# A change to a kernel

A Trainium2 kernel in raw Bass. Each change is traced through the code before it is run; then its result is given, and at the end why.

## The inputs

From the reference program:

~~~python
kernel_name = 'mk_gnn_resnorm_d2_gnn_r16_a52e92'
~~~

The reference program's inputs, by name, type and shape:

~~~text
x: float32 [3125, 256]
src: int32 [103125]
dst: int32 [103125]
edge_weight: float32 [103125]
L0_gnn_W1: float32 [256, 256]
L0_gnn_b1: float32 [256]
L0_gnn_W2: float32 [256, 256]
L0_gnn_b2: float32 [256]
L1_gnn_Wl1: float32 [256, 256]
L1_gnn_Wr1: float32 [256, 256]
L1_gnn_att1: float32 [4, 64]
L1_gnn_b1: float32 [256]
L1_gnn_Wl2: float32 [256, 256]
L1_gnn_Wr2: float32 [256, 256]
L1_gnn_att2: float32 [1, 256]
L1_gnn_b2: float32 [256]
~~~

## The kernel

This version passes the check below. Parts that the changes do not touch are left out, as marked.

~~~python
from contextlib import ExitStack
import numpy as np
import concourse.bass as bass
from concourse import mybir
from concourse.alu_op_type import AluOpType as ALU
ACT = mybir.ActivationFunctionType
AX = mybir.AxisListType
F32 = mybir.dt.float32
F32R = mybir.dt.float32r
BF16 = mybir.dt.bfloat16
I32 = mybir.dt.int32
TN = 125
CH = 256
GR = 5
GPT = TN // GR
BLK = 32
ROW = 256
KP = 17
# ... lines 19 to 32 stand in the diff
    def raised(self, by):
        self.value += by
        return (self, self.value)
class Queues:
    def __init__(self, sem):
        self.lists = {n: [] for n in ("sync", "tensor", "vector", "scalar", "gpsimd")}
        self.done = {n: Counter(sem(f"{n}_done")) for n in ("tensor", "vector", "scalar", "gpsimd")}
    def put(self, engine, fn, after=(), counter=None, by=1):
        token = counter.raised(by) if counter else None
        self.lists[engine].append((fn, [a for a in after if a], counter, by))
        return token
    def pe(self, fn, after=(), last=False):
        return self.put("tensor", fn, after, self.done["tensor"] if last else None)
    def dve(self, fn, after=()):
        return self.put("vector", fn, after, self.done["vector"])
    def act(self, fn, after=()):
        return self.put("scalar", fn, after, self.done["scalar"])
    def pool(self, fn, after=()):
        return self.put("gpsimd", fn, after, self.done["gpsimd"])
    def dma(self, counter, out, in_, after=(), engine="sync"):
        return self.put(engine, lambda e: e.dma_start(out, in_), after, counter, 16)
    def emit(self, engine, e):
        seen = {}
        for fn, after, counter, by in self.lists[engine]:
            for c, value in after:
                if seen.get(c, 0) < value:
                    e.wait_ge(c.handle, value)
                    seen[c] = value
# ... lines 61 to 67 left out
def reach(E, N):
    degree = max(E / N, 1.0)
# ... lines 70 to 73 left out
        for half in range(2):
# ... lines 75 to 88 left out
    NJ = NT // 5
    p = np.arange(128, dtype=np.float32)[:, None]
    R = 5 * KP
# ... lines 92 to 108 left out
    sh, order = np.zeros((128, R), np.float32), np.zeros((128, R), np.float32)
# ... lines 110 to 116 left out
    s2, hm = np.zeros((128, 2 * KP), np.float32), np.zeros((128, 4), np.float32)
# ... lines 118 to 133 left out
    return np.ascontiguousarray(np.concatenate(list(parts.values()), axis=1).astype(np.float32)), where
def gnn_program(nc, A, NT, E, where):
    NJ = NT // 5
    N = NT * TN
    R = 5 * KP
    NROW = NT * KP
    NB = A["first"].shape[1]
    CW = A["dsort"].shape[1] - 1
    NP = NT * KP
    SC = NT * TN
# ... lines 144 to 147 left out
    Q = Queues(sem)
    cnt = lambda name: Counter(sem(name))
# ... lines 150 to 157 left out
    PS = [ctx.enter_context(nc.psum_tensor(f"bank{i}", [128, 512], F32)) for i in range(8)]
    CON = sb("con", [128, A["const"].shape[1]])
    K = lambda name, p=128: CON[0:p, where[name][0]:where[name][1]]
    IOTA = K("iota")[:, 0:TN + 1]
    IDN = K("ident")
# ... lines 163 to 174 left out
    LAST = sb("last", [128, NJ, 2, R])
# ... lines 176 to 181 left out
    t_con = Q.dma(d_con, CON[:], A["const"])
    def loaded(counter, out, in_, after=(), engine="sync"):
        return Q.dma(counter, out, in_, after, engine)
    gcn = ExitStack()
    sg = lambda name, shape, dt=F32: gcn.enter_context(nc.sbuf_tensor(name, shape, dt))
    HP = [sg(f"hp{i}", [TN, NT, CH]) for i in range(2)]
    RING = sg("ring", [128, NRING, SC])
    FLD = sg("fld", [128, NJ, 2, 3, TN])
    early = HP[1][:].rearrange("p t c -> p (t c)")
    GSD = early[:, 0:2 * ROW * NJ].bitcast(I32).rearrange("p (j c) -> p j c", j=NJ)
    GEW = early[:, 2 * ROW * NJ:3 * ROW * NJ].rearrange("p (j c) -> p j c", j=NJ)
    TSD = early[0:R, 3 * ROW * NJ:5 * ROW * NJ].bitcast(I32).rearrange("p (j c) -> p j c", j=NJ)
    XST = [sg(f"xst{i}", [TN, CH]) for i in range(3)]
    OHW = 12
    OHS = sg("ohs", [128, OHW, 2, TN + 1])
    W1S = sg("w1s", [128, 2, CH])
    CNT = sg("cnt", [TN, NJ])
    CNB = sg("cnb", [TN, NJ])
    STF = sg("stf", [TN, NJ])
    STI = sg("sti", [TN, NJ], I32)
    IXF = sg("ixf", [R, NJ])
    IXI = sg("ixi", [R, NJ], I32)
    GF = [sg(f"gf{i}", [TN, ROW]) for i in range(6)]
    KS = [[sg(f"ks{i}_{j}", [TN, ROW]) for i in range(3)] for j in range(2)]
    DEG = sg("deg", [TN, NJ, GR])
    VAL = sg("val", [TN, NJ])
    DGR = sg("dgr", [NT, TN])
    DG = [sg(f"dg{i}", [TN, NT]) for i in range(3)]
    HT = [sg(f"ht{i}", [128, 2, TN]) for i in range(2)]
    ZB = [sg(f"zb{i}", [TN, CH]) for i in range(4)]
    XL = [sg(f"xl{i}", [TN, CH + 4]) for i in range(2)]
    SMALL = [sg(f"small{i}", [TN, 16]) for i in range(2)]
    XRS = [sg(f"xrs{i}", [TN, 2 * CH]) for i in range(2)]
    PF = [XRS[i // 2][0:R, (i % 2) * CH:(i % 2 + 1) * CH] for i in range(4)] + [sg(f"pf{i}", [R, ROW]) for i in range(4, 7)]
    PB = sg("pb", [R, ROW], BF16)
    PM = sg("pm", [R, 772], BF16)
    LF = sg("lf", [R, NJ, ROW])
    FL = [sg(f"fl{i}", [R, NJ]) for i in range(5)]
    CS = sg("cs", [R, NJ, 2])
    CSB = sg("csb", [4, NROW, 2])
    VALT = sg("valt", [R, 2 * NJ])
    CSP = sg("csp", [R, NJ, 2])
    STAT = sg("stat", [128, 4])
    SUMS = sg("sums", [1, 8])
    DSI = RING[:, 1, SC - CW - 1:SC].bitcast(I32)
# ... lines 227 to 300 stand in the diff
    t_w2 = loaded(d_w2, W2S[:], A["W2"].rearrange("(k p) n -> p k n", p=128))
    for l in range(2):
        loaded(d_wl, WL[l][:, :, 0:CH], A[f"Wl{l + 1}"].rearrange("(k p) n -> p k n", p=128))
        t_wl = loaded(d_wl, WR[l][:, :, 0:CH], A[f"Wr{l + 1}"].rearrange("(k p) n -> p k n", p=128))
        loaded(d_at, ATB[l][:], A[f"att{l + 1}"].broadcast_to([128, CH]))
        t_at = loaded(d_at, ATC[l][:], A[f"att{l + 1}c"])
    t_fld = [None] * NJ
    t_deg = [None] * NJ
    t_ksfree = [None, None]
# ... lines 310 to 328 stand in the diff
        for r in range(GR):
            t_deg[j] = Q.dve(lambda e, r=r: e.scalar_tensor_tensor(GF[2][:] if r % 2 else GF[3][:], drel[:], float(r), eww[:], op0=ALU.is_equal, op1=ALU.mult, accum_out=DEG[:, j, r:r + 1]), [t6, t_deg[j]])
        t_fields.append(t_deg[j])
# ... lines 332 to 340 stand in the diff
    ROWS_AT = [LG + 2 * jj for jj in range(NJ)]
    build_banks = (0, 1, 2)
    t_bank = [None] * 3
    t_oh = [None] * OHW
    ring_free = [[] for _ in range(NRING)]
    t_at_tile = [None] * NT
    quart = [(q * 4, min(4, GPT - q * 4)) for q in range((GPT + 3) // 4)]
    slot_no = [0]
    bank_no = [0]
    d_ad = [cnt(f"d_ad{i}") for i in range(NRING)]
    def build_quartet(t, q):
        g0, ng = quart[q]
        bk = bank_no[0] % 3
        bank_no[0] += 1
        bank = PS[build_banks[bk]]
        for gi in range(ng):
            g = t * GPT + g0 + gi
            j, p = g // TN, g % TN
            for half in range(2):
                o = slot_no[0] % OHW
                slot_no[0] += 1
                put = Q.pool if half and (t not in ROWS_AT or q < 3) else Q.dve
                t1 = put(lambda e, j=j, p=p, half=half, o=o: e.tensor_scalar(OHS[:, o, 0, :], IOTA, FLD[:, j, half, 0, p:p + 1], None, op0=ALU.is_equal), [t_fld[j], t_oh[o], t_uns])
                t2 = Q.dve(lambda e, j=j, p=p, half=half, o=o: e.tensor_scalar(OHS[:, o, 1, :], IOTA, FLD[:, j, half, 1, p:p + 1], FLD[:, j, half, 2, p:p + 1], op0=ALU.is_equal, op1=ALU.mult), [t_fld[j], t_oh[o], t_uns])
                tm = Q.pe(lambda e, gi=gi, half=half, o=o, bank=bank: e.matmul(bank[0:TN, gi * TN:(gi + 1) * TN], OHS[:, o, 0, 0:TN], OHS[:, o, 1, 0:TN], start=(half == 0), stop=(half == 1)), [t1, t2, t_bank[bk]], last=True)
                t_oh[o] = tm
# ... lines 367 to 373 stand in the diff
    def apply_part(t, s0, s1, layer, acc, first_after):
        bank = PS[3 + acc]
        tm = None
        for s in range(s0, s1):
            tm = Q.pe(lambda e, s=s: e.matmul(bank[0:TN, 0:CH], RING[0:TN, t % NRING, s * TN:(s + 1) * TN], HP[layer][:, s, :], start=(s == 0), stop=(s == NT - 1)), [t_hp[layer][s]] + first_after, last=(s == NT - 1))
        return tm
    t_z = [None] * 4
    t_ht = [None, None]
    t_pt = [None]
    t_pm = [None]
    def post1_vec(t, tm, acc):
        z, h = ZB[0], ZB[1]
        t1 = Q.dve(lambda e: e.tensor_tensor(z[:], PS[3 + acc][0:TN, 0:CH], HP[0][:, t, :], op=ALU.add), [tm, t_z[0]])
        t_acc[acc] = t1
        t2 = Q.dve(lambda e: e.scalar_tensor_tensor(z[:], z[:], DIS[:, t:t + 1], BB[0][:], op0=ALU.mult, op1=ALU.add), [t1, t_b])
        t3 = Q.dve(lambda e: e.scalar_tensor_tensor(h[:], z[:], 0.01, z[:], op0=ALU.mult, op1=ALU.max), [t2, t_z[1]])
        t_z[0] = t3
        return t3
    def transposes(src, t_src, k):
        for c in range(2):
            tp = Q.pe(lambda e, c=c: e.matmul(PS[5][:, c * TN:(c + 1) * TN], src[:, c * 128:(c + 1) * 128], IDN[0:TN, 0:TN], start=True, stop=True, is_transpose=True), [t_src, t_pt[0]], last=(c == 1))
        te = Q.act(lambda e: e.activation(HT[k][:], PS[5][:, 0:2 * TN].rearrange("p (k n) -> p k n", k=2), ACT.Copy), [tp, t_ht[k]])
        t_pt[0] = te
        return tp, te
    def post1_mm(t, te, k):
        for c in range(2):
            tm = Q.pe(lambda e, c=c: e.matmul(PS[6][0:TN, 0:CH], HT[k][:, c, :], W2S[:, c, :], start=(c == 0), stop=(c == 1)), [te, t_w2, t_pm[0]], last=(c == 1))
        t_ht[k] = tm
        tv = Q.act(lambda e: e.activation(HP[1][:, t, :], PS[6][0:TN, 0:CH], ACT.Copy, scale=DIS[:, t:t + 1]), [tm] + early_read)
        t_pm[0] = tv
        t_hp[1][t] = tv
    def dis_chain():
        d_deg = cnt("d_deg")
        tw = Q.dma(d_deg, DEGD.rearrange("(j p r) -> p j r", j=NJ, p=TN), DEG[:], list(t_deg))
        tr = Q.dma(d_deg, DGR[:], DEGD.rearrange("(t n) -> t n", t=NT), [tw])
        tp = Q.pe(lambda e: e.matmul(PS[7][0:TN, 0:NT], DGR[:], IDN[0:NT, 0:NT], start=True, stop=True, is_transpose=True), [tr, t_fldfree[0]], last=True)
        t1 = Q.dve(lambda e: e.tensor_scalar(DG[0][:], PS[7][0:TN, 0:NT], 1.0, None, op0=ALU.add), [tp])
        t_fldfree[0] = t1
        t2 = Q.dve(lambda e: e.tensor_scalar(DG[1][:], DG[0][:], 0.0, None, op0=ALU.is_gt), [t1])
        t3 = Q.dve(lambda e: e.tensor_tensor(DG[2][:], DG[0][:], DG[1][:], op=ALU.mult), [t2])
        t4 = Q.dve(lambda e: e.scalar_tensor_tensor(DG[0][:], DG[1][:], -1.0, DG[2][:], op0=ALU.mult, op1=ALU.add), [t3])
        t5 = Q.dve(lambda e: e.tensor_scalar(DG[2][:], DG[0][:], 1.0, None, op0=ALU.add), [t4])
        t6 = Q.act(lambda e: e.activation(DG[0][:], DG[2][:], ACT.Sqrt), [t5])
        t7 = Q.dve(lambda e: e.reciprocal(DG[2][:], DG[0][:]), [t6])
        t8 = Q.dve(lambda e: e.tensor_tensor(DIS[:], DG[2][:], DG[1][:], op=ALU.mult), [t7])
        for t in range(NT):
            t_hp[0][t] = Q.act(lambda e, t=t: e.activation(HP[0][:, t, :], HP[0][:, t, :], ACT.Copy, scale=DIS[:, t:t + 1]), [t8, t_raw[t]])
# ... lines 421 to 424 left out
    def rows_of_tiles(jj):
        src, dst = TSD[:, jj, 0:ROW], TSD[:, jj, ROW:2 * ROW]
        df, sf, dl, eq, p1, p2, ge = (x[:, :] for x in PF)
        a = t_pfree[0] + [t_pad]
        t1 = Q.pool(lambda e: e.tensor_copy(df, dst), [t_tsd[jj]] + a)
        t2 = Q.pool(lambda e: e.tensor_copy(sf, src), a)
        t3 = Q.pool(lambda e: e.tensor_scalar(dl, df, K("v125", R)[:, jj:jj + 1], None, op0=ALU.subtract), [t1, t_con])
        t4 = Q.pool(lambda e: e.tensor_tensor(ge[:, 0:ROW - 1], df[:, 1:ROW], df[:, 0:ROW - 1], op=ALU.subtract))
        t5 = Q.pool(lambda e: e.tensor_scalar(p1, df, df[:, 0:1], BIG, op0=ALU.is_equal, op1=ALU.mult))
        t6 = Q.pool(lambda e: e.tensor_scalar(p2, df, df[:, ROW - 1:ROW], BIG, op0=ALU.is_equal, op1=ALU.mult))
        t7 = Q.pool(lambda e: e.tensor_scalar(PB[:], dl, K("win", R), None, op0=ALU.subtract), [t3])
        t8 = Q.pool(lambda e: e.tensor_scalar(eq[:, 0:ROW - 1], ge[:, 0:ROW - 1], 0.0, BIG, op0=ALU.is_equal, op1=ALU.mult), [t4])
# ... lines 437 to 442 left out
        for half in range(2):
# ... lines 444 to 447 left out
        for half in range(2):
# ... lines 449 to 451 left out
        for half in range(2):
# ... lines 453 to 457 left out
        t_fldfree[0] = te2
# ... lines 459 to 461 left out
    def chains_of_rows():
        tp = Q.pe(lambda e: e.matmul(PS[7][0:R, 0:NJ], K("sh85", R), FL[0][:], start=True, stop=True), [t_row[-1], t_fldfree[0]], last=True)
        t1 = Q.dve(lambda e: e.tensor_scalar(FL[2][:], PS[7][0:R, 0:NJ], K("k16", R), None, op0=ALU.add), [tp])
        t2 = Q.dve(lambda e: e.tensor_tensor(FL[3][:], FL[0][:], FL[1][:], op=ALU.is_equal))
        t3 = Q.dve(lambda e: e.tensor_tensor(FL[4][:], FL[2][:], FL[1][:], op=ALU.is_equal), [t1])
        t4 = Q.dve(lambda e: e.tensor_scalar(CS[:, :, 0], FL[3][:], 1.0, BIG, op0=ALU.subtract, op1=ALU.mult), [t2])
        t5 = Q.dve(lambda e: e.tensor_scalar(CS[:, :, 1], FL[4][:], 1.0, BIG, op0=ALU.subtract, op1=ALU.mult), [t3])
        t6 = Q.dve(lambda e: e.tensor_scalar(LF[:, :, ROW - 1], FL[4][:], -1.0, 1.0, op0=ALU.mult, op1=ALU.add), [t3])
        d_cs = cnt("d_cs")
        tq = Q.pe(lambda e: e.matmul(PS[7][0:R, 0:2 * NJ], K("order", R), CS[:].rearrange("p j c -> p (j c)"), start=True, stop=True), [t4, t5, t1], last=True)
        t5b = Q.dve(lambda e: e.tensor_copy(CSP[:].rearrange("p j c -> p (j c)"), PS[7][0:R, 0:2 * NJ]), [tq])
        tw = Q.dma(d_cs, CSD.rearrange("j p c -> p j c"), CSP[:], [t5b])
        tr = Q.dma(d_cs, CSB[:].rearrange("p n c -> p (n c)"), CSD.rearrange("(o j) p c -> o (j p c)", o=1).broadcast_to([4, 2 * NROW]), [tw])
        t_fldfree[0] = t5b
        for jj in range(NJ):
            for half in range(2):
                tq = Q.pe(lambda e, jj=jj, half=half: e.matmul(PS[7][:, half * R:(half + 1) * R], LF[:, jj, half * 128:(half + 1) * 128], IDN[0:R, 0:R], start=True, stop=True, is_transpose=True), [t6, t_fldfree[0]], last=(half == 1))
            t_fldfree[0] = Q.dve(lambda e, jj=jj: e.tensor_copy(LAST[:, jj, :, :], PS[7][:, 0:2 * R].rearrange("p (h n) -> p h n", h=2)), [tq])
        t7 = Q.dve(lambda e: e.memset(CRF[:, 0:1], -BIG))
        t8 = Q.dve(lambda e: e.tensor_copy(CRF[:, 1:1 + NROW], CSB[:, :, 1]), [tr])
        t9 = Q.dve(lambda e: e.tensor_tensor(ARV[:], CSB[:, :, 0], CSB[:, :, 1], op=ALU.add), [tr])
        t10 = Q.dve(lambda e: e.tensor_tensor(AFW[:], CSB[:, :, 0], CRF[:, 0:NROW], op=ALU.add), [t7, t8])
        return t10
    def verdict():
        t1 = Q.dve(lambda e: e.tensor_reduce(STAT[0:TN, 0:1], VAL[:], axis=AX.X, op=ALU.add), [t_fields[-1], t_stat])
        t2 = Q.dve(lambda e: e.tensor_reduce(STAT[0:R, 1:2], VALT[:], axis=AX.X, op=ALU.add), t_pfree[1])
        tp = Q.pe(lambda e: e.matmul(PS[7][0:1, 0:3], K("ones"), STAT[:, 0:3], start=True, stop=True), [t1, t2, t_uns, t_fldfree[0]], last=True)
        t3 = Q.dve(lambda e: e.tensor_scalar(SUMS[:, 0:2], PS[7][0:1, 0:2], float(E), None, op0=ALU.not_equal), [tp])
        t4 = Q.dve(lambda e: e.tensor_scalar(SUMS[:, 2:3], PS[7][0:1, 2:3], 0.0, None, op0=ALU.not_equal))
        t5 = Q.dve(lambda e: e.tensor_reduce(SUMS[:, 4:5], SUMS[:, 0:3], axis=AX.X, op=ALU.max), [t3, t4])
        t_fldfree[0] = t4
        return Q.dve(lambda e: e.tensor_copy(FLAG[:, 0:1], SUMS[:, 4:5]), [t5])
    def attention_weights():
        prev = []
        for l in range(2):
            H = HS[l]
            t0 = Q.dve(lambda e, l=l: e.memset(AZ[l][:], 0.0))
            for half in range(2):
                if H == 1:
                    t = Q.dve(lambda e, l=l, half=half: e.tensor_scalar(AZ[l][:, half, 4:5], ATC[l][:, half:half + 1], 0.4, None, op0=ALU.mult), [t0, t_at])
                else:
                    t = Q.dve(lambda e, l=l, half=half: e.tensor_scalar(AZ[l][:, half, 4 + 10 * half:4 + 10 * half + 6:5], K("mb"), ATC[l][:, half:half + 1], 0.4, op0=ALU.mult, op1=ALU.mult), [t0, t_at, t_con])
            for W in (WL[l], WR[l]):
                at = ATB[l][:].unsqueeze(1).broadcast_to([128, 2, CH])
                t1 = Q.dve(lambda e, W=W, at=at: e.tensor_tensor(ATW[0][:], W[:, :, 0:CH], at, op=ALU.mult), [t_wl, t_at] + prev)
                t2 = Q.dve(lambda e, H=H: e.tensor_reduce(ATR[:, :, 0:H], ATW[0][:].rearrange("p k (h c) -> p k h c", h=H), axis=AX.X, op=ALU.add), [t1] + prev)
                t3 = Q.dve(lambda e, W=W, H=H: e.tensor_scalar(W[:, :, CH:CH + H], ATR[:, :, 0:H], 0.6, None, op0=ALU.mult), [t2])
                prev = [t3]
            t4 = Q.dve(lambda e, l=l: e.tensor_scalar(ATB[l][:], ATB[l][:], 0.4, None, op0=ALU.mult), prev)
            prev = [t4, t]
        return prev
# ... lines 513 to 525 stand in the diff
    parts = [round(i * NT / len(quart)) for i in range(len(quart) + 1)]
    for it in range(NT + LG + 2):
        ta = it - LG
# ... lines 529 to 534 stand in the diff
                t_z[1], t_te = transposes(ZB[1], t_h, ta % 2)
            if q == 5 and ta - 1 in last1:
                post1_mm(ta - 1, t_te, ta % 2)
            if 0 <= ta < NT:
                tm = apply_part(ta, parts[q], parts[q + 1], 0, ta % 2, [t_at_tile[ta], t_acc[ta % 2]])
        if it < NT:
            r = it % NRING
            stored[r] = Q.dma(d_ad[r], AD[it], RING[0:TN, r, :], [t_at_tile[it]])
# ... lines 543 to 555 stand in the diff
            columns_of_tiles(ROWS_AT.index(it - 1), *rows)
        if it == ROWS_AT[-1] + 2:
            early_read.append(t_row[-1])
            t_chain = chains_of_rows()
            t_flag = verdict()
    order = list(range(NT - NRING, NT)) + list(range(NT - NRING))
    slot = {t: t % NRING for t in order[:NRING]}
    for i in range(NRING, NT):
        slot[order[i]] = slot[order[i - NRING]]
    t_in = {t: t_at_tile[t] for t in order[:NRING]}
# ... lines 566 to 572 stand in the diff
    t_xro = [{}, {}]
    t_xl, t_xrs = [None, None], [None, None]
    def norm(y, t_y, yc, out, sm, t_sum, free, sq):
        t1 = Q.dve(lambda e: e.tensor_scalar(sm[:, 1:2], sm[:, 0:1], -1.0 / CH, None, op0=ALU.mult), [t_sum])
        t2 = Q.dve(lambda e: e.tensor_scalar(yc, y, sm[:, 1:2], None, op0=ALU.add), [t1, t_y])
        t3 = Q.act(lambda e: e.activation(sq, yc, ACT.Square, accum_out=sm[:, 2:3]), [t2])
        t4 = Q.dve(lambda e: e.tensor_scalar(sm[:, 3:4], sm[:, 2:3], 1.0 / CH, EPS, op0=ALU.mult, op1=ALU.add), [t3])
        t5 = Q.act(lambda e: e.activation(sm[:, 4:5], sm[:, 3:4], ACT.Sqrt), [t4])
        t6 = Q.dve(lambda e: e.reciprocal(sm[:, 5:6], sm[:, 4:5]), [t5])
        return Q.dve(lambda e: e.tensor_scalar(out, yc, sm[:, 5:6], None, op0=ALU.mult), [t6] + free)
    def post2_vec(i, t, tm):
        acc, b = i % 2, i % 3
        sm = SMALL[i % 2]
        z, y, yc, x1 = (ZB[k][:] for k in range(4))
        tl = t_xs[i]
        t1 = Q.dve(lambda e: e.tensor_tensor(z, PS[3 + acc][0:TN, 0:CH], HP[1][:, t, :], op=ALU.add), [tm, t_z[0]])
        t_acc[acc] = t1
        t2 = Q.dve(lambda e: e.scalar_tensor_tensor(y, z, DIS[:, t:t + 1], BB[1][:], op0=ALU.mult, op1=ALU.add), [t1, t_z[1]])
        t3 = Q.dve(lambda e: e.scalar_tensor_tensor(z, y, 1.0, XST[b][:], op0=ALU.mult, op1=ALU.add, accum_out=sm[:, 0:1]), [t2, tl, t_sm[i % 2]])
        t_xsfree[b] = t3
        t4 = norm(z, t3, yc, x1, sm, t3, [t_z[3], t_x1read[0]], y)
# ... lines 594 to 597 left out
    def tables(l, t, k, t_ht_ready, HTk, M1, M2, XLk, XRk, free1, free2, w, cols):
        H = HS[l]
        for c in range(2):
            tm1 = Q.pe(lambda e, c=c: e.matmul(M1[0:TN, 0:CH + H], HTk[:, c, :], WL[l][:, c, :], start=(c == 0), stop=(c == 1)), [t_ht_ready] + t_attw + free1, last=(c == 1))
        ta = Q.act(lambda e: e.activation(XLk[:, 0:CH + H], M1[0:TN, 0:CH + H], ACT.Copy), [tm1, t_xl[k]] + t_lsf[k])
        td = Q.dma(d_tab[l][k], TAB[l][t * TN:(t + 1) * TN, :], XLk[:, 0:CH + H], [ta])
        t_xl[k] = td
        t_tab[l].append(td)
        yield ta
        for c in range(2):
            tm2 = Q.pe(lambda e, c=c: e.matmul(M2[0:TN, 0:CH + H], HTk[:, c, :], WR[l][:, c, :], start=(c == 0), stop=(c == 1)), free2, last=(c == 1))
        t_ht[k] = tm2
        th = Q.act(lambda e: e.activation(XRk[:, 0:CH].bitcast(F32R), M2[0:TN, 0:CH], ACT.Copy), [tm2, t_xrs[k]])
        th2 = Q.act(lambda e: e.activation(ARN[l][:, t, :], M2[0:TN, CH:CH + H], ACT.Copy))
        yield th2
        tl = Q.dve(lambda e: e.tensor_tensor(XRk[:, CH:2 * CH].bitcast(F32R), M2[0:TN, 0:CH], XRk[:, 0:CH], op=ALU.subtract), [th2])
# ... lines 614 to 616 left out
        t1 = Q.dve(lambda e: e.tensor_tensor(w[0], M2[0:TN, 0:CH], XLk[:, 0:CH], op=ALU.add), [ta] + cols)
        t2 = Q.dve(lambda e: e.tensor_tensor(LSF[l][:, t, :], M2[0:TN, CH:CH + H], XLk[:, CH:CH + H], op=ALU.add))
        yield t2
        ta2 = Q.act(lambda e: e.activation(w[1], w[0], ACT.Abs), [t1] + cols)
        t3 = Q.dve(lambda e: e.tensor_tensor(w[0], w[1], ATB[l][0:TN, :], op=ALU.mult), [ta2])
        t4 = Q.dve(lambda e: e.tensor_reduce(w[2][:, 0:H], w[0].rearrange("p (h c) -> p h c", h=H), axis=AX.X, op=ALU.add), [t3] + cols)
        t5 = Q.dve(lambda e: e.tensor_tensor(LSF[l][:, t, :], LSF[l][:, t, :], w[2][:, 0:H], op=ALU.add), [t4, t2])
# ... lines 624 to 631 left out
    prev = None
# ... lines 633 to 738 left out
    def attention(l, tab_ready, xr_ready):
# ... lines 740 to 804 left out
        def logits(c):
# ... lines 806 to 817 left out
            if n == NCH - 1:
                tl = linear(t, t * KP + KP - 1)
                for a in range(2):
                    tm = Q.pe(lambda e, a=a: e.matmul(bank[:, a * 128:(a + 1) * 128], ALB[:, a, :], IDN, start=False, stop=(a == 1), is_transpose=True, skip_group_check=True), [tl], last=(a == 1))
                t_alb[0] = tm
            return tm
        def softmax_rows(t, tl, it):
# ... lines 825 to 827 left out
            bank = PS[LBK[b]]
# ... lines 829 to 832 left out
            def s1():
                t1 = Q.dve(lambda e: e.tensor_tensor_scan(F1[:], F[:, 0:ROW], Lrow, -BIG, op0=ALU.add, op1=ALU.max), [tl, t_m3[t], st1[0]])
                t2 = Q.dve(lambda e: e.tensor_tensor_scan(F2[:, ::-1], F[:, ROW:0:-1], F1[:, ::-1], -BIG, op0=ALU.add, op1=ALU.max), [t1, st1[0]])
                st["g"] = t2
                st["sg"] = Q.dve(lambda e: e.tensor_tensor(SGM[:].rearrange("p (x k) -> p x k", x=2), S2.rearrange("p (x k) -> p x k", x=2), F2[:, 0:ROW:ROW - 1].unsqueeze(2).broadcast_to([128, 2, KP]), op=ALU.mult), [t2, st1[0]])
            def s2():
                chp = bank[0:H, ROW:ROW + 2 * KP]
                tp = Q.pe(lambda e: e.matmul(chp, K("hm")[:, 0:H], SGM[:], start=True, stop=True), [st["sg"]], last=True)
                row = slice(t * KP, (t + 1) * KP)
                t1 = Q.dve(lambda e: e.tensor_tensor_scan(VW[0:H, KP:2 * KP], AFW[0:H, row], chp[:, KP:2 * KP], -BIG, op0=ALU.add, op1=ALU.max), [tp, t_chain])
                t2 = Q.dve(lambda e: e.tensor_tensor_scan(VW[0:H, 0:KP][:, ::-1], ARV[0:H, row][:, ::-1], chp[:, 0:KP][:, ::-1], -BIG, op0=ALU.add, op1=ALU.max))
                t3 = Q.dve(lambda e: e.tensor_tensor(CC[0:H, 1, 1:KP], VW[0:H, KP:2 * KP - 1], CRF[0:H, t * KP + 1:(t + 1) * KP], op=ALU.add), [t1, t_cc0, st2[0]])
                st["cc"] = Q.dve(lambda e: e.tensor_tensor(CC[0:H, 0, 0:KP - 1], VW[0:H, 1:KP], CRF[0:H, t * KP + 1:(t + 1) * KP], op=ALU.add), [t2])
            def s3():
                exp_ = bank[:, ROW + 64:ROW + 64 + 2 * KP]
                tp = Q.pe(lambda e: e.matmul(exp_, K("hmt", 4)[0:H, :], CC[0:H, :, :].rearrange("p x k -> p (x k)"), start=True, stop=True), [st["cc"]], last=True)
                st2[0] = tp
                t1 = Q.dve(lambda e: e.tensor_tensor(SGM[:], exp_, S2, op=ALU.mult), [tp])
                t2 = Q.dve(lambda e: e.tensor_reduce(CRL[:], SGM[:].rearrange("p (x k) -> p x k", x=2), axis=AX.X, op=ALU.add), [t1])
                t3 = Q.dve(lambda e: e.scalar_tensor_tensor(F1[:], Pm, CRL[:, 1:2], F2[:], op0=ALU.add, op1=ALU.max), [t2])
                t4 = Q.dve(lambda e: e.scalar_tensor_tensor(F3[:], Sm, CRL[:, 0:1], F1[:], op0=ALU.add, op1=ALU.max), [t3, st3[0]])
                t_m3free[b] = t4
                t5 = Q.dve(lambda e: e.tensor_tensor(F2[:], Lrow, F3[:], op=ALU.subtract), [t4])
                st["e"] = Q.act(lambda e: e.activation(EX[:], F2[:], ACT.Exp), [t5, st3[0]])
                st1[0] = st["e"]
            def s4():
                for x, src in ((0, EX), (1, F3)):
                    for a in range(2):
                        tp = Q.pe(lambda e, x=x, a=a, src=src: e.matmul(bank[:, (2 * x + a) * 128:(2 * x + a + 1) * 128], src[:, a * 128:(a + 1) * 128], IDN, start=True, stop=True, is_transpose=True), [st["e"]], last=(x == 1 and a == 1))
                st3[0] = tp
                for a in range(2):
                    v = bank[:, a * 128:(a + 1) * 128].rearrange("p (g x) -> p g x", g=4)[:, :, 0:20].rearrange("p g (h k) -> p g h k", k=5)[:, :, 0:H, 0:4]
                    out = GV[:, r0:r0 + 16, a, CH:CH + H].rearrange("p (k g) h -> p g h k", g=4)
                    t1 = Q.dve(lambda e, out=out, v=v: e.tensor_copy(out, v), [tp])
                v = bank[:, 0:256].rearrange("p (a n) -> p a n", a=2)[:, :, 4:4 + 5 * H:5]
                t_ex[t] = Q.dve(lambda e: e.tensor_copy(GV[:, r0 + 16, :, CH:CH + H], v), [tp])
            def s5():
                for a in range(2):
                    v = bank[:, 256 + a * 128:256 + (a + 1) * 128].rearrange("p (g x) -> p g x", g=4)[:, :, 0:20].rearrange("p g (h k) -> p g h k", k=5)[:, :, 0:H, 0:4]
                    out = GV[:, r0:r0 + 16, a, CH + H:CH + 2 * H].rearrange("p (k g) h -> p g h k", g=4)
                    last = LAST[:, j, a, c0:c0 + 16].rearrange("p (k g) -> p g k", g=4).unsqueeze(2).broadcast_to([128, 4, H, 4])
                    t1 = Q.dve(lambda e, out=out, v=v, last=last: e.tensor_tensor(out, v, last, op=ALU.mult), [t_ex[t]])
# ... lines 875 to 881 stand in the diff
            r = q % RP
            j, c = place(t, i)
            t_scaled[q] = []
            for a in range(2):
                o = oh_no[0] % NOH
                oh_no[0] += 1
                b0, b1 = blocks[2 * i + a]
                w = (b1 - b0 + 1) * BL
                Q.dve(lambda e, a=a, o=o, b0=b0, w=w: e.tensor_scalar(OH[o][:, 0:w], K("iota")[:, b0 * BL:b0 * BL + w], DLS[:, j, a, c:c + 1], None, op0=ALU.is_equal), [t_oh2[o]])
                rows = GV[:, r, a, 0:CH]
                if H == 1:
                    t2 = Q.dve(lambda e, a=a, rows=rows: e.tensor_scalar(rows, rows, GV[:, r, a, CH:CH + 1], None, op0=ALU.mult), [t_ex[t]])
                else:
                    rv = rows.rearrange("p (h c) -> p h c", h=H)
                    t2 = Q.dve(lambda e, a=a, rv=rv: e.tensor_tensor(rv, rv, GV[:, r, a, CH:CH + H].unsqueeze(2).broadcast_to([128, H, C]), op=ALU.mult), [t_ex[t]])
                t_scaled[q].append((o, t2))
        seen_block = {}
        def sums(c):
# ... lines 900 to 902 left out
            for i in range(a_, b_):
                for a in range(2):
                    b0, b1 = blocks[2 * i + a]
                    for blk in range(b0, b1 + 1):
                        todo[blk].append((i, a, blk - b0))
            later = {blk for m in range(n + 1, NCH) for i in range(*CHUNKS[m]) for a in range(2) for blk in range(blocks[2 * i + a][0], blocks[2 * i + a][1] + 1)}
            count = sum(len(x) for x in todo)
            first = [t_scaled[t * KP + b_ - 1][1][1]] + (t_aggfree[t % 2] if n == 0 else [])
            while any(todo):
                for blk in range(4):
                    if not todo[blk]:
                        continue
                    i, a, s = todo[blk].pop(0)
# ... lines 916 to 918 left out
                    start = seen_block.setdefault((t, blk), True)
                    seen_block[(t, blk)] = False
                    stop = not todo[blk] and blk not in later
                    tm = Q.pe(lambda e, o=o, s=s, r=r, a=a, blk=blk, start=start, stop=stop: e.matmul(PS[AGG[t % 2]][blk * BL:(blk + 1) * BL, 0:GW], OH[o][:, s * BL:(s + 1) * BL], GV[:, r, a, 0:GW], start=start, stop=stop, skip_group_check=True), first, last=(count == 0))
                    first = []
# ... lines 924 to 929 left out
        def finish(t, tm, it):
# ... lines 931 to 988 left out
            else:
# ... lines 990 to 992 left out
                def f3():
                    t1 = Q.dve(lambda e: e.scalar_tensor_tensor(o2, o1, 1.0, X1T[b][:], op0=ALU.mult, op1=ALU.add, accum_out=sm[:, 48:49]), [st["o"], t_x1t[t]])
                    t_x1tfree[b] = t1
                    t2 = Q.dve(lambda e: e.tensor_scalar(sm[:, 49:50], sm[:, 48:49], -1.0 / CH, None, op0=ALU.mult), [t1])
                    t3 = Q.dve(lambda e: e.tensor_scalar(yc[:, n, :], o2, sm[:, 49:50], None, op0=ALU.add), [t2] + t_ycfree[y])
# ... lines 998 to 1002 left out
                def f4():
                    if n == NG5 - 1 or t == NT - 1:
# ... lines 1005 to 1007 left out
                        t3 = Q.dve(lambda e: e.reciprocal(SSQ[y][:, 1, 0:w], SSQ[y][:, 2, 0:w]), [t2])
                        for i in range(w):
                            t4 = Q.dve(lambda e, i=i: e.tensor_scalar(yc[:, i, :], yc[:, i, :], SSQ[y][:, 1, i:i + 1], None, op0=ALU.mult), [t3])
                        t0 = t - n
                        td = Q.dma(d_out[y], A["out"][t0 * TN:(t + 1) * TN, :].rearrange("(t p) c -> p t c", p=TN), yc[:, 0:w, :], [t4])
                        t_ycfree[y] = [td]
                steps = (f0, f1, f2, f3, f4)
            for n_, f in enumerate(steps):
                at(it + 1 + n_, f)
        t_wfree2 = []
        LEAD = RP - LAGC - 6
# ... lines 1019 to 1026 left out
        due = {}
        it = 0
        while it < NP + LAGC + 8 or sched:
            if it < NP:
                t, i = it // KP, it % KP
                if i == 2 and t + 1 < NT:
                    load_windows(t + 1)
                if i == 9 and t + 1 < NT:
                    load_masks(t + 1)
                n = chunk_of[i]
                c = t * NCH + n
                if i == CHUNKS[n][0] + 1 and c + 1 < NT * NCH:
                    onehot_t(c + 1)
                    if c + 1 + NOT < NT * NCH:
# ... lines 1041 to 1047 stand in the diff
                f()
            if 0 <= it - LAGC < NP:
                scale(it - LAGC)
            for c in due.pop(it, []):
# ... lines 1052 to 1058 stand in the diff
                    finish(x // KP, tm, it)
            if it + LEAD < NP:
                gather(it + LEAD)
            it += 1
    attention(0, t_tab[0], t_xro[0])
    attention(1, t_tab[1], t_xro[1])
    ended = [(Q.done[n], Q.done[n].value) for n in Q.done] + [(c, c.value) for c in d_out + d_tab[1] + d_xr[1]]
    for n in Q.lists:
        Q.put(n, None, ended)
    gat.close()
    W = {"2": W2S, "l0": WL[0], "r0": WR[0], "l1": WL[1], "r1": WR[1]}
    return ctx, Q, FLAG, general_path(nc, ctx, sem, A, NT, E, PS, IOTA, IDN, K("pidx", TN), W, BB, DIS)
class Serial:
    ENGINES = ("sync", "tensor", "vector", "scalar", "gpsimd")
# ... lines 1073 to 1076 left out
    def once(self, *steps):
        self.rounds.append((None, steps))
    def loop(self, count, *steps):
        self.rounds.append((count, steps))
    def run(self, name, e, steps, i):
        at = gathered = 0
        for engine, fns in steps:
            if engine == name:
                if at:
                    e.wait_ge(self.chain, at)
                for f in fns:
                    ins = f(e, i)
                    if engine == "sync":
                        ins.then_inc(self.chain, 16)
                if engine == "gpsimd":
# ... lines 1092 to 1095 left out
                elif engine != "sync":
                    ins.then_inc(self.chain, 1)
            at += 16 * len(fns) if engine == "sync" else 1
# ... lines 1099 to 1119 left out
def general_path(nc, ctx, sem, A, NT, E, PS, IOTA, IDN, PIDX, W, BB, DIS):
    N = NT * TN
# ... lines 1122 to 1126 left out
    S = Serial(sem)
    off = lambda ap: bass.IndirectOffsetOnAxis(ap=ap, axis=0)
# ... lines 1129 to 1144 left out
    GR, GX, GW_ = sb("gr", [128, CH + 4]), sb("gx", [128, CH]), sb("gw", [128, CH])
# ... lines 1146 to 1256 left out
        tmp = TMP[:, 0:CK * H * 128].rearrange("p (r h e) -> p r h e", r=CK, h=H)
# ... lines 1258 to 1303 left out
    N = NT * TN
# ... lines 1305 to 1330 left out
    ctx, Q, FLAG, general = gnn_program(nc, A, NT, E, where)
# ... lines 1332 to 1347 left out
    NT, E = a["x"].shape[0] // TN, a["src"].shape[0]
# ... lines 1349 to 1360 left out
    A = {k[3:]: nc.dram_tensor(k, v.shape, mybir.dt.from_np(v.dtype), kind="ExternalInput").ap() for k, v in arrays.items()}
# ... lines 1362 to 1365 left out
~~~

## The check

Each version is built for the chip and then run in the instruction-level simulator with its race detector on. The run must end, and the outputs must be finite and agree with the reference within bounds. A version can fail by a data race, a semaphore race, a deadlock, NaN or inf, wrong values, a read of memory that it has not written, or a refusal by the build. The simulator fills memory that was never written with NaN and refuses most reads of bytes that still belong to an earlier tile. The race detector takes semaphore waits and drains, with what follows from them, as order. Queue order serves between TensorE's matmuls and transposes, except in the row-tile case below; on another engine it does not order a compute instruction's write after an earlier compute instruction's read, whatever the distance. It also counts as data races, when nothing orders them, two engines on one PSUM bank and 32-partition quadrant, reads included; two matmuls from different row tiles of one tiling mode into one bank and quadrant; and two Pool instructions in which different Q7 cores both read or both write the same 16 partitions, the cores being counted from each operand's start partition. A wait on an engine's compute instruction covers its earlier compute instructions. Most reads of SBUF or PSUM bytes last written under another tensor's name are refused, padding included.

## Change 1, to the kernel above

~~~diff
--- before.py
+++ after.py
@@ -19,14 +19,17 @@
 BIG = 2.0 ** 100
 MAGIC = 12582912.0
 EPS = 1.0e-5
-LG = 2
+LG = 1
+DIS_AT = 2
+ATTW_AT = 3
+XBLK_AT = (10, 18)
 NRING = 4
 RP = 2 * KP
 BL = 32
 WIN = 62
 WINS = (0, 31, 63)
 CHUNKS = ((0, 4), (4, 8), (8, 12), (12, KP))
-LAGC = 24
+LAGC = 22
 class Counter:
     def __init__(self, handle):
         self.handle, self.value = handle, 0
@@ -227,74 +230,65 @@
     ATW = [sg("atw0", [128, 2, CH])]
     ATR = sg("atr", [128, 2, 4])
     ring_flat = RING[:].rearrange("p r c -> p (r c)")
-    FIRST = HP[1][:].rearrange("p t c -> p (t c)")[:, 0:NB]
-    FIRSTI = ring_flat[0:TN, 0:NB].bitcast(I32)
-    d_sort = cnt("d_sort")
-    d_first, d_w1, d_w2, d_b, d_wl, d_at = (cnt(n) for n in ("d_first", "d_w1", "d_w2", "d_b", "d_wl", "d_at"))
-    t_first = loaded(d_first, FIRSTI, A["first"][0:1, :].broadcast_to([TN, NB]), engine="scalar")
-    t_w1 = loaded(d_w1, W1S[:], A["W1"].rearrange("(k p) n -> p k n", p=128), engine="scalar")
-    t_dsi = loaded(d_sort, DSI, A["dsort"], engine="scalar")
-    d_x = [cnt(f"d_x{i}") for i in range(3)]
-    xTv = ring_flat[:, (NRING - 2) * SC:(NRING - 2) * SC + 2 * N].rearrange("p (k n) -> p k n", k=2)
-    t_cvt = Q.dve(lambda e: e.tensor_copy(FIRST, FIRSTI), [t_first])
+    FIRST = ring_flat[0:TN, 0:NB].bitcast(I32)
+    d_first, d_sort, d_w1, d_w2, d_b, d_wl, d_at = (cnt(n) for n in ("d_first", "d_sort", "d_w1", "d_w2", "d_b", "d_wl", "d_at"))
+    t_first = loaded(d_first, FIRST, A["first"][0:1, :].broadcast_to([TN, NB]), engine="scalar")
+    t_w1 = loaded(d_w1, W1S[:], A["W1"].rearrange("(k p) n -> p k n", p=128))
+    d_x = [cnt(f"d_x{i}") for i in range(NJ)]
+    t_xin = [loaded(d_x[j], HP[0][:, 5 * j:5 * j + 5, :], A["x"][5 * j * TN:5 * (j + 1) * TN, :].rearrange("(t p) c -> p t c", p=TN), [t_first]) for j in range(NJ)]
+    t_dsi = loaded(d_sort, DSI, A["dsort"])
     junk = OHS[:].rearrange("p a b c -> p (a b c)").bitcast(BF16)
     junk_act = FLD[:].rearrange("p j h f n -> p (j h f n)").bitcast(BF16)
-    t_cnt, t_sti = None, []
     t_nv = Q.dve(lambda e: e.tensor_scalar(CNB[:], K("v5", TN), -1.0, 0.5, op0=ALU.mult, op1=ALU.add), [t_con])
-    for j in range(NJ):
-        if j % 2 == 0:
-            t_cnt = Q.dve(lambda e, j=j: e.tensor_scalar(junk[0:TN, 0:NB], FIRST, K("v5", TN)[:, j:j + 1], None, op0=ALU.is_lt, op1=ALU.add, accum_out=CNT[:, j:j + 1]), [t_cvt, t_con, t_cnt])
-            t_stf = Q.dve(lambda e, j=j: e.tensor_scalar(STF[:, j:j + 1], CNT[:, j:j + 1], -1.0, 0.0, op0=ALU.add, op1=ALU.max), [t_cnt])
-            t_sti.append(Q.dve(lambda e, j=j: e.tensor_copy(STI[:, j:j + 1], STF[:, j:j + 1]), [t_stf]))
-        else:
-            t_cnta = Q.act(lambda e, j=j: e.activation(junk_act[0:TN, 0:NB], FIRST, ACT.Sign, bias=CNB[:, j:j + 1], accum_out=CNT[:, j:j + 1]), [t_cvt, t_nv] + ([t_cnta] if j > 1 else []))
-            t_sti.append(None)
+    t_cnt, t_cnta, t_sti = None, None, [None] * NJ
     for j in range(1, NJ, 2):
-        t_1 = Q.dve(lambda e, j=j: e.tensor_scalar(STF[:, j:j + 1], CNT[:, j:j + 1], -0.5, NB / 2 - 1.0, op0=ALU.mult, op1=ALU.add), [t_cnta])
-        t_stf = Q.dve(lambda e, j=j: e.tensor_scalar(STF[:, j:j + 1], STF[:, j:j + 1], 0.0, None, op0=ALU.max), [t_1])
+        t_cnta = Q.act(lambda e, j=j: e.activation(junk_act[0:TN, 0:NB], FIRST, ACT.Sign, bias=CNB[:, j:j + 1], accum_out=CNT[:, j:j + 1]), [t_first, t_nv, t_cnta])
+        t_sti[j] = t_cnta
+    for j in range(0, NJ, 2):
+        t_cnt = Q.dve(lambda e, j=j: e.tensor_scalar(junk[0:TN, 0:NB], FIRST, K("v5", TN)[:, j:j + 1], None, op0=ALU.is_lt, op1=ALU.add, accum_out=CNT[:, j:j + 1]), [t_first, t_con, t_cnt])
+        t_stf = Q.dve(lambda e, j=j: e.tensor_scalar(STF[:, j:j + 1], CNT[:, j:j + 1], -1.0, 0.0, op0=ALU.add, op1=ALU.max), [t_cnt])
         t_sti[j] = Q.dve(lambda e, j=j: e.tensor_copy(STI[:, j:j + 1], STF[:, j:j + 1]), [t_stf])
-    if NJ == 1:
-        t_cnta = t_cvt
-    t_stat = Q.dve(lambda e: e.memset(STAT[:], 0.0))
-    t_uns = Q.dve(lambda e: e.scalar_tensor_tensor(junk[:, 0:CW], DSI[:, 0:CW], 0.0, DSI[:, 1:CW + 1], op0=ALU.add, op1=ALU.is_gt, accum_out=STAT[:, 2:3]), [t_dsi, t_stat, t_cnt])
+        if j + 1 < NJ:
+            t_1 = Q.dve(lambda e, j=j + 1: e.tensor_scalar(STF[:, j:j + 1], CNT[:, j:j + 1], -0.5, NB / 2 - 1.0, op0=ALU.mult, op1=ALU.add), [t_sti[j + 1]])
+            t_stf = Q.dve(lambda e, j=j + 1: e.tensor_scalar(STF[:, j:j + 1], STF[:, j:j + 1], 0.0, None, op0=ALU.max), [t_1])
+            t_sti[j + 1] = Q.dve(lambda e, j=j + 1: e.tensor_copy(STI[:, j:j + 1], STF[:, j:j + 1]), [t_stf])
+    t_counted = [t_cnt, t_cnta]
     off = lambda ap: bass.IndirectOffsetOnAxis(ap=ap, axis=0)
     d_gsd, d_gew, d_tsd = ([cnt(f"{n}{j}") for j in range(NJ)] for n in ("d_gsd", "d_gew", "d_tsd"))
     t_gsd = []
     for j in range(NJ):
-        t_1 = Q.put("gpsimd", lambda e, j=j: e.indirect_dma_start(out=GSD[:, j, :], out_offset=None, in_=A["sd"], in_offset=off(STI[:, j:j + 1])), [t_sti[j], t_cvt, t_cnt, t_cnta], d_gsd[j], 16)
+        t_1 = Q.put("gpsimd", lambda e, j=j: e.indirect_dma_start(out=GSD[:, j, :], out_offset=None, in_=A["sd"], in_offset=off(STI[:, j:j + 1])), [t_sti[j]], d_gsd[j], 16)
         t_2 = Q.put("gpsimd", lambda e, j=j: e.indirect_dma_start(out=GEW[:, j, :], out_offset=None, in_=A["ew"], in_offset=off(STI[:, j:j + 1])), [], d_gew[j], 16)
         t_gsd.append([t_1, t_2])
-    t_xload, t_xt_read = [None] * 3, [None] * 3
-    t_xw = []
-    t_ptfree = [None, None]
-    t_xtw = []
-    for t in range(NT):
-        b = t % 3
-        tl = loaded(d_x[b], XST[b][:], A["x"][t * TN:(t + 1) * TN, :], [t_xt_read[b]])
-        bank = PS[5 + t % 2]
-        Q.pe(lambda e, b=b, bank=bank: e.matmul(bank[:, 0:TN], XST[b][:, 0:128], IDN[0:TN, 0:TN], start=True, stop=True, is_transpose=True), [tl, t_con, t_ptfree[t % 2]])
-        tt = Q.pe(lambda e, b=b, bank=bank: e.matmul(bank[:, TN:2 * TN], XST[b][:, 128:256], IDN[0:TN, 0:TN], start=True, stop=True, is_transpose=True), last=True)
-        t_xt_read[b] = tt
-        te = Q.act(lambda e, t=t, bank=bank: e.activation(xTv[:, :, t * TN:(t + 1) * TN], bank[:, 0:2 * TN].rearrange("p (k n) -> p k n", k=2), ACT.Copy), [tt])
-        t_ptfree[t % 2] = te
-        t_xtw.append(te)
-    t_hpfree = [None] * 2
+    t_blk = []
+    def source_blocks(j):
+        b = XST[j % 2][:]
+        Q.act(lambda e: e.activation(b, GSD[:, j, 0:ROW], ACT.Copy, scale=1.0 / TN, bias=0.5 / TN - 0.5), t_gsd[j] + [t_blkfree[j % 2]])
+        t_1 = (Q.done["scalar"], Q.done["scalar"].value)
+        t_2 = Q.act(lambda e: e.activation(b, b, ACT.Copy, bias=MAGIC), [t_1])
+        t_blk.append(Q.act(lambda e: e.activation(b, b, ACT.Copy, bias=-MAGIC), [t_2]))
+    t_blkfree = [None, None]
+    xTv = ring_flat[:, (NRING - 2) * SC:(NRING - 2) * SC + 2 * N].rearrange("p (k n) -> p k n", k=2)
+    t_ptfree, t_hpfree = [None, None], [None, None]
     t_hp = [[None] * NT for _ in range(2)]
-    t_raw = []
-    for t in range(NT):
-        bank = PS[3 + t % 2]
-        Q.pe(lambda e, t=t, bank=bank: e.matmul(bank[0:TN, 0:CH], xTv[:, 0, t * TN:(t + 1) * TN], W1S[:, 0, :], start=True, stop=False), [t_xtw[t], t_w1, t_hpfree[t % 2]])
-        tm = Q.pe(lambda e, t=t, bank=bank: e.matmul(bank[0:TN, 0:CH], xTv[:, 1, t * TN:(t + 1) * TN], W1S[:, 1, :], start=False, stop=True), last=True)
-        te = Q.act(lambda e, t=t, bank=bank: e.activation(HP[0][:, t, :], bank[0:TN, 0:CH], ACT.Copy), [tm])
-        t_hpfree[t % 2] = te
-        t_raw.append(te)
+    t_raw, t_xtw = [], []
+    for t in range(NT + 1):
+        if t < NT:
+            bank = PS[5 + t % 2]
+            for c in range(2):
+                tt = Q.pe(lambda e, t=t, c=c, bank=bank: e.matmul(bank[:, c * TN:(c + 1) * TN], HP[0][:, t, c * 128:(c + 1) * 128], IDN[0:TN, 0:TN], start=True, stop=True, is_transpose=True), [t_xin[t // 5], t_con, t_ptfree[t % 2]], last=(c == 1))
+            t_ptfree[t % 2] = Q.act(lambda e, t=t, bank=bank: e.activation(xTv[:, :, t * TN:(t + 1) * TN], bank[:, 0:2 * TN].rearrange("p (k n) -> p k n", k=2), ACT.Copy), [tt])
+            t_xtw.append(t_ptfree[t % 2])
+        if t:
+            u = t - 1
+            bank = PS[3 + u % 2]
+            for c in range(2):
+                tm = Q.pe(lambda e, u=u, c=c, bank=bank: e.matmul(bank[0:TN, 0:CH], xTv[:, c, u * TN:(u + 1) * TN], W1S[:, c, :], start=(c == 0), stop=(c == 1)), [t_xtw[u], t_w1, t_hpfree[u % 2]], last=(c == 1))
+            t_hpfree[u % 2] = Q.act(lambda e, u=u, bank=bank: e.activation(HP[0][:, u, :], bank[0:TN, 0:CH], ACT.Copy), [tm])
+            t_raw.append(t_hpfree[u % 2])
+        if t in XBLK_AT:
+            source_blocks(XBLK_AT.index(t))
     t_xt_done = t_raw[-1]
-    t_ixp = Q.pe(lambda e: e.matmul(PS[7][0:R, 0:NJ], K("sel85", TN), STF[:], start=True, stop=True), [t_stf, t_con], last=True)
-    t_ixf = Q.dve(lambda e: e.tensor_scalar(IXF[:], PS[7][0:R, 0:NJ], K("k8", R), None, op0=ALU.add), [t_ixp])
-    t_tsd = []
-    t_ixi = Q.dve(lambda e: e.tensor_copy(IXI[:], IXF[:]), [t_ixf])
-    for j in range(NJ):
-        t_tsd.append(Q.put("gpsimd", lambda e, j=j: e.indirect_dma_start(out=TSD[:, j, :], out_offset=None, in_=A["sd"], in_offset=off(IXI[:, j:j + 1])), [t_ixi], d_tsd[j], 16))
     t_b = None
     for i, n in enumerate(("b1", "b2", "b3", "b4")):
         t_b = loaded(d_b, BB[i][:], A[n].broadcast_to([TN, CH]))
@@ -310,19 +304,18 @@
     def fields(j):
         src, dst, ew = GSD[:, j, 0:ROW], GSD[:, j, ROW:2 * ROW], GEW[:, j, :]
         slo, key, eww = KS[j % 2]
-        drel, blk, ge, tmp, one, blk2 = (g[:] for g in GF)
+        drel, ge, one = (GF[i][:] for i in (0, 2, 4))
+        blk = XST[j % 2][:]
         prev = [t_fields[-1]] if t_fields else []
         t1 = Q.dve(lambda e: e.tensor_scalar(drel, dst, K("v5", TN)[:, j:j + 1], None, op0=ALU.subtract), t_gsd[j] + [t_con] + prev)
-        t2 = Q.dve(lambda e: e.tensor_scalar(blk, src, 1.0 / TN, 0.5 / TN - 0.5, op0=ALU.mult, op1=ALU.add), prev)
+        t7 = Q.dve(lambda e: e.scalar_tensor_tensor(slo[:], blk, -float(TN), src, op0=ALU.mult, op1=ALU.add), [t_blk[j], t_ksfree[j % 2]])
         t4 = Q.dve(lambda e: e.tensor_scalar(ge, drel, 0.0, None, op0=ALU.is_ge), [t1])
-        t2b = Q.dve(lambda e: e.tensor_scalar(tmp, blk, MAGIC, None, op0=ALU.add), [t2])
+        t8 = Q.dve(lambda e: e.scalar_tensor_tensor(key[:], blk, float(GR), drel, op0=ALU.mult, op1=ALU.add))
+        t_blkfree[j % 2] = t8
         t5 = Q.dve(lambda e: e.scalar_tensor_tensor(one, drel, float(GR), ge, op0=ALU.is_lt, op1=ALU.mult, accum_out=VAL[:, j:j + 1]), [t4])
-        t3 = Q.dve(lambda e: e.tensor_scalar(blk2, tmp, MAGIC, None, op0=ALU.subtract), [t2b])
-        t6 = Q.dve(lambda e: e.tensor_tensor(eww[:], one, ew, op=ALU.mult), [t5, t_ksfree[j % 2]])
-        t7 = Q.dve(lambda e: e.scalar_tensor_tensor(slo[:], blk2, -float(TN), src, op0=ALU.mult, op1=ALU.add), [t3])
-        t8 = Q.dve(lambda e: e.scalar_tensor_tensor(key[:], blk2, float(GR), drel, op0=ALU.mult, op1=ALU.add), [t3])
-        t_fields.append(t8)
-        return t6, t7, t8
+        t6 = Q.dve(lambda e: e.tensor_tensor(eww[:], one, ew, op=ALU.mult), [t5])
+        t_fields.append(t6)
+        return t6, t7, t6
     t_fields = []
     def degrees(j, t6):
         eww, drel = KS[j % 2][2], GF[0]
@@ -332,9 +325,8 @@
     def field_transposes(j, t8):
         for half in range(2):
             for f in range(3):
-                tp = Q.pe(lambda e, f=f, half=half: e.matmul(PS[7][:, f * TN:(f + 1) * TN], KS[j % 2][f][:, half * 128:(half + 1) * 128], IDN[0:TN, 0:TN], start=True, stop=True, is_transpose=True), [t8, t_ixf, t_fldfree[0]], last=(f == 2))
-            order = (0, 1, 2)
-            t_fldfree[0] = Q.act(lambda e, half=half: e.activation(FLD[:, j, half, :, :], PS[7][:, 0:3 * TN].rearrange("p (f n) -> p f n", f=3), ACT.Copy), [tp])
+                tp = Q.pe(lambda e, f=f, half=half: e.matmul(PS[7][:, f * TN:(f + 1) * TN], KS[j % 2][f][:, half * 128:(half + 1) * 128], IDN[0:TN, 0:TN], start=True, stop=True, is_transpose=True), [t8, t_fldfree[0]], last=(f == 2))
+                t_fldfree[0] = Q.act(lambda e, half=half: e.activation(FLD[:, j, half, :, :], PS[7][:, 0:3 * TN].rearrange("p (f n) -> p f n", f=3), ACT.Copy), [tp])
         t_fld[j] = t_fldfree[0]
         t_ksfree[j % 2] = tp
     t_fldfree = [None]
@@ -367,7 +359,7 @@
         r = t % NRING
         dst = RING[0:TN, r, :].rearrange("p (s g d) -> p g s d", s=NT, g=GPT)[:, g0:g0 + ng, :, :]
         src = bank[0:TN, 0:ng * TN].rearrange("p (g c) -> p g c", g=ng)[:, :, 0:NT * GR].rearrange("p g (s d) -> p g s d", d=GR)
-        alias = [[t_cvt], [t_uns], [t_xt_done], [t_xt_done]][r]
+        alias = [t_counted, t_counted + [t_uns], [t_xt_done], [t_xt_done]][r]
         t_at_tile[t] = Q.act(lambda e: e.activation(dst, src, ACT.Copy), [tm] + ring_free[r] + alias)
         t_bank[bk] = t_at_tile[t]
     t_acc = [None, None]
@@ -513,13 +505,20 @@
     PX = GF[5]
     t_pm0 = Q.pool(lambda e: e.memset(PM[:], 0.0))
     t_pad = Q.dma(d_rows, M3D[NROW:NROW + 3, :], PM[0:3, :], [t_pm0])
-    pending = list(range(NJ))
-    def prepare(j):
+    for j in range(NJ):
         t6, _, t8 = fields(j)
         degrees(j, t6)
         field_transposes(j, t8)
         early_read.append(t_deg[j])
-    prepare(pending.pop(0))
+        if j + 2 < NJ:
+            source_blocks(j + 2)
+    t_stat = Q.dve(lambda e: e.memset(STAT[:], 0.0))
+    t_uns = Q.dve(lambda e: e.scalar_tensor_tensor(junk[:, 0:CW], DSI[:, 0:CW], 0.0, DSI[:, 1:CW + 1], op0=ALU.add, op1=ALU.is_gt, accum_out=STAT[:, 2:3]), [t_dsi, t_stat, t_cnt])
+    t_ixp = Q.pe(lambda e: e.matmul(PS[7][0:R, 0:NJ], K("sel85", TN), STF[:], start=True, stop=True), [t_stf, t_con, t_fldfree[0]], last=True)
+    t_ixf = Q.dve(lambda e: e.tensor_scalar(IXF[:], PS[7][0:R, 0:NJ], K("k8", R), None, op0=ALU.add), [t_ixp])
+    t_fldfree[0] = t_ixf
+    t_ixi = Q.dve(lambda e: e.tensor_copy(IXI[:], IXF[:]), [t_ixf])
+    t_tsd = []
     stored = [None] * NRING
     last1 = {}
     t_rows_ready = []
@@ -529,6 +528,8 @@
         for q in range(len(quart)):
             if it < NT:
                 build_quartet(it, q)
+            if it == 0 and q == DIS_AT:
+                dis_chain()
             if q == 1 and ta - 1 in last1:
                 t_h = post1_vec(ta - 1, last1[ta - 1], (ta - 1) % 2)
             if q == 3 and ta - 1 in last1:
@@ -543,13 +544,11 @@
         if 0 <= ta < NT:
             ring_free[ta % NRING] = [tm, stored[ta % NRING]]
             last1[ta] = tm
-        if it < LG:
-            for j in (pending if it == LG - 1 else pending[:1]):
-                prepare(j)
-            pending = [] if it == LG - 1 else pending[1:]
-        if it == LG - 1:
-            dis_chain()
+        if it == ATTW_AT:
             t_attw = attention_weights()
+        if it == 0:
+            for j in range(NJ):
+                t_tsd.append(Q.put("gpsimd", lambda e, j=j: e.indirect_dma_start(out=TSD[:, j, :], out_offset=None, in_=A["sd"], in_offset=off(IXI[:, j:j + 1])), [t_ixi], d_tsd[j], 16))
         if it in ROWS_AT:
             rows = rows_of_tiles(ROWS_AT.index(it))
         if it - 1 in ROWS_AT:
@@ -566,7 +565,7 @@
     d_xs = [cnt(f"d_xs{i}") for i in range(3)]
     d_xo, d_tab = [cnt(f"d_xo{i}") for i in range(2)], [[cnt(f"d_tab{l}{i}") for i in range(2)] for l in range(2)]
     d_xr = [[cnt(f"d_xro{l}{i}") for i in range(2)] for l in range(2)]
-    t_xsfree = [t_xt_read[i] for i in range(3)]
+    t_xsfree = [t_blkfree[0], t_blkfree[1], None]
     t_sm = [None, None]
     t_x1 = {}
     t_tab = [[], []]
@@ -875,7 +874,7 @@
                 v = bank[:, 256:512].rearrange("p (a n) -> p a n", a=2)[:, :, 4:4 + 5 * H:5]
                 last = LAST[:, j, :, c0 + 16].unsqueeze(2).broadcast_to([128, 2, H])
                 t_lfree[b] = t_ex[t] = Q.dve(lambda e: e.tensor_tensor(GV[:, r0 + 16, :, CH + H:CH + 2 * H], v, last, op=ALU.mult), [t_ex[t]])
-            for n, f in enumerate((s1, s2, s3, s4, s5)):
+            for n, f in ((0, s1), (0, s2), (1, s3), (2, s4), (2, s5)):
                 at(it + n, f)
         def scale(q):
             t, i = q // KP, q % KP
@@ -1041,7 +1040,7 @@
                         load_targets(c + 1 + NOT)
                 expand(it)
                 if i == CHUNKS[n][1] - 1:
-                    due.setdefault(it + 2, []).append(c)
+                    due.setdefault(it + 1, []).append(c)
             if it >= LAGC - 2 and (it - LAGC + 2) % KP == 0 and (it - LAGC + 2) // KP < NT:
                 load_self((it - LAGC + 2) // KP)
             for f in sched.pop(it, []):
@@ -1052,7 +1051,7 @@
                 tl = logits(c)
                 if c % NCH == NCH - 1:
                     softmax_rows(c // NCH, tl, it + 1)
-            x = it - LAGC - 1
+            x = it - LAGC - 2
             if 0 <= x < NP and x % KP in [b - 1 for _, b in CHUNKS]:
                 tm = sums(x // KP * NCH + chunk_of[x % KP])
                 if x % KP == KP - 1:
~~~

### Trace

1. Hunks in order.
 - Constants: `LG` 2 to 1, new `DIS_AT`, `ATTW_AT`, `XBLK_AT`, and `LAGC` 24 to 22.
 - The counts are reordered, `source_blocks` on ACT uses `XST[0..1]`, and the x transposes (banks 5, 6) and W1 matmuls (banks 3, 4) share one loop.
 - The unsorted test, the `IXF` chain (bank 7) and the `TSD` gathers move later.
 - `fields`: `blk` comes from `XST`, and the step order changes.
 - `field_transposes`: the wait on `t_ixf` and the `order` line go, and the ACT copy out of `PS[7]` changes its indent.
 - `alias` now uses `t_counted`.
 - All `fields`, `degrees` and `field_transposes` calls run before the main loop. `dis_chain` moves to it 0, q 2, `attention_weights` to it 3, and the TSD gathers to it 0.
 - `t_xsfree` is taken from `t_blkfree`. Softmax stages, `due` and the sums lag shift.

2. Constants. With `LG = 1`, `ROWS_AT` is 1, 3, 5, and so on. `rows_of_tiles(0)` at it 1 uses `t_tsd[0]`, which is appended at it 0. `apply_part` first runs at it 1 and uses `t_hp[0]`, set by `dis_chain` at it 0. Names exist before their use.

3. `FIRST` and the counts. Quartet stores into slot 0 wait `t_counted`, that is `t_cnt` and `t_cnta`, and slot 1 adds `t_uns` for `DSI`. Does an odd column's `STF` read `CNT` too early? `[t_sti[j + 1]]` still holds the ACT token at that point, so the wait is there. If NJ is even, the last `t_stf` is the odd one and comes last on DVE, so a wait on it covers all columns.

4. x in `HP[0]`. For t=0 the transposes wait `t_xin[0]`. The ACT copy writes `xTv`, the W1 matmuls wait `t_xtw[0]`, and ACT then overwrites `HP[0][:, 0, :]` after `[tm]`. That `tm` follows the transposes that read tile 0, since `t_xtw[0]` waits `tt`. For t=NT only the matmul half runs. The read-before-overwrite concern closes on `[t_xtw[u], t_w1, t_hpfree[u % 2]]`.

5. `source_blocks`. The first ACT copy waits `t_gsd[j]` and `t_blkfree[j % 2]`, the second waits the explicit first token, and the third waits `t_2`. `fields` waits `t_blk[j]` before `t7`; `t8` follows it on DVE and reads the same `blk`. Block 2 is requested after `fields(0)` has set `t_blkfree[0]`. The `XST` reuse closes.

6. `field_transposes`. The lines are now:
 `for f in range(3):`
 `tp = Q.pe(... PS[7][:, f * TN:(f + 1) * TN] ..., [t8, t_fldfree[0]], last=(f == 2))`
 `t_fldfree[0] = Q.act(... PS[7][:, 0:3 * TN] ..., [tp])`, at the same indent as `tp`, hence inside the f loop.
 The old copy stood one level out and ran once per half. Now there are three copies per half.

7. By hand for j=0, half=0, f=0. `last=(f == 2)` is False, so `pe` passes `counter` None and `put` returns `token = None`. The ACT entry's `after` is `[None]`, which `[a for a in after if a]` strips. So this ACT copy carries no wait. PE writes columns 0:125 of bank 7 on 128 partitions after waiting `t8`; ACT reads columns 0:375 of the same bank and partitions.

8. Does an earlier ACT wait cover it? ACT's preceding work on PE is the `HP[0]` copy of tile NT-1, waiting the last W1 `tm`. That matmul is earlier on the PE queue than the f=0 transpose, so waiting for it says nothing about the transpose. PE's f=0 waits `t8` (DVE) and `t_fldfree[0]`, which is None at first, so PE does not wait for ACT either. Neither direction is ordered. The Trainium skill's PSUM page states that a TensorE write and a ScalarE read on one bank and quadrant at once collide, whether or not the bytes overlap. Here columns 0:125 overlap as well.

9. f=1: PE waits the f=0 ACT token, so that pair is ordered, but `tp` is again None. ACT's second copy is unordered against the f=1 write to columns 125:250. f=2: `tp` has a token and ACT waits for it, so the final `FLD` contents would be right. The same two unordered pairs recur for half 1 and for each j.

10. A second fault in the same lines: at j=0, half=0, f=0, columns 125:375 of `PS[7]` have had no write in any printed line. The former early user, `t_ixp`, touches only `[0:R, 0:NJ]` and now comes later. So the first ACT copy also reads unwritten PSUM, which would be NaN fill. The race in step 7 meets the same instruction: ACT reads the bytes PE is writing with nothing between them. Timing suggests PE's f=0 may be issued while ACT still finishes the last `HP[0]` copy, since `fields(0)` depends only on early gathers and `t_blk[0]`, queued at t=10. The conflict may then already exist when the read takes place. That timing is likely, not certain.

11. Main loop and the rest. `dis_chain` waits `t_fldfree[0]` for bank 7, and `t_ixp` waits it too. HP[1] writes begin at it 2 and wait `early_read`, which holds every `t_deg`. TSD begins at column `3 * ROW * NJ`, tile 3·NJ of HP[1]. With `LG = 1`, tile 3·NJ is written at it 3·NJ+2, while `early_read` gains the last row token at it 2·NJ+1, so that write waits it.

12. Later shifts. `due` moves to it+1 and the sums lag to `LAGC + 2`, so the sums are issued at it 24+q where they were at 25+q; `scale(q)` at it 22+q precedes them. Softmax stages s1 and s2 share an iteration, in queue order, with explicit tokens. Much of the ring reuse there lies in omitted lines, so nothing is claimed from it.

13. Weighing. The deciding lines are the mis-indented ACT copy and `last=(f == 2)`. An unordered PE write and ACT read in bank 7 exists on every schedule, for each j and half. The unwritten columns at the first copy are the close rival, since that same instruction reads them. The final f=2 copy hides both from the values, so wrong output is not the mode. The forecast is a data race between TensorE and ScalarE on `PS[7]`, with the unwritten read as the alternative first report.

Verdict before the run: it fails with a data race (chance of passing: 3 in 100).

### Result

The version failed with a data race.

~~~text
PsumBankConflict: PSUM bank conflict (core 0): Activation READ(bank7) and the earlier PE WRITE(bank7) both use PSUM bank 7, partitions 0-31, and nothing orders them: the earlier instruction is PE instruction #101 and engine Activation is only synchronized with PE instructions through #100.
Prior Instruction I-2261 :  PE Matmult wait:S[vector_done]>=22 out=[dt.float32@bank7_set:[[512, 128], [1, 125]]] in=[dt.float32@con_set+128:[[699, 125], [1, 125]], dt.float32@ks0_0_set:[[256, 125], [1, 128]]] start_tensor_calc=True stop_tensor_calc=True is_transpose=True tile_size=(128, 128) tile_position=(0, 0) 
Current Instruction I-33926 : ACT Activation out=[dt.float32@fld_set:[[3750, 128], [1, 375]]] in=[dt.float32@bank7_set:[[512, 128], [1, 375]], 0, 1, 0] func=ActivationFunctionType.Copy  update:S[scalar_done]++1
~~~

## Trying a fix

Steps 6 to 8 found this fault: PE instruction #101 is the transpose writing columns 0:125 of bank 7 from ks0_0, and the Activation reads 375 columns while synchronized only through #100. The copy must return to once per half, after the transpose with the token.

~~~diff
--- before.py
+++ after.py
@@ -327,5 +327,5 @@
             for f in range(3):
                 tp = Q.pe(lambda e, f=f, half=half: e.matmul(PS[7][:, f * TN:(f + 1) * TN], KS[j % 2][f][:, half * 128:(half + 1) * 128], IDN[0:TN, 0:TN], start=True, stop=True, is_transpose=True), [t8, t_fldfree[0]], last=(f == 2))
-                t_fldfree[0] = Q.act(lambda e, half=half: e.activation(FLD[:, j, half, :, :], PS[7][:, 0:3 * TN].rearrange("p (f n) -> p f n", f=3), ACT.Copy), [tp])
+            t_fldfree[0] = Q.act(lambda e, half=half: e.activation(FLD[:, j, half, :, :], PS[7][:, 0:3 * TN].rearrange("p (f n) -> p f n", f=3), ACT.Copy), [tp])
         t_fld[j] = t_fldfree[0]
         t_ksfree[j % 2] = tp
~~~

The single copy per half waits for the f=2 token, which covers all three transposes, so all 375 columns are written and ordered before ACT reads them. The next half waits for that copy through `t_fldfree[0]`, and `t_ixp` and `dis_chain` continue the same chain. No space is added, and counters follow the emitted entries. The remaining risk is a second fault in the shortened attention lags or reordered prologue, partly in left-out lines; the printed waits look complete. Chance of passing: 88 in 100.

The patched version passed the check.

The pass confirms the cause: with the copy once per half, its wait on the f=2 token covers all three transposes. That cures the fault and also removes the read of unwritten columns that step 10 raised. The patch gives up only the misplaced copies and keeps the rest of the change. The forecast left attention code in left-out lines open, and the check found nothing there. The patched version was not run on a chip.

## Why change 1 failed

The deciding rule is in the check: two engines on one PSUM bank and 32-partition quadrant need an order, reads included. Before the change, the copy stood outside the f loop and received the token of the third transpose, and a wait on that instruction covers the earlier ones.

A chip is exposed too: the Trainium skill's PSUM page says such an overlap raises `PSUM_COLLISION` and that colliding readers mostly get wrong data.

The trace in hindsight. The forecast was right. Steps 6 to 8 decided it, and step 8's account of the newest earlier PE wait agrees with the message.

Step 10's unwritten columns 125:375 also follow from the failing lines; the run stopped at the bank conflict and did not report them. Step 10's timing remark was a guess, marked as likely. Step 12 left open the ring reuse that lies in left-out lines; the patched version passed with those shifts in place.

To carry over. When a copy is re-indented into a loop whose producer raises its counter only on the last trip, check the token it receives on the other trips: here it is None and the wait vanishes.
